# Four transformer layers with modulated attention and gated feed-forward blocks

A Trainium2 kernel in Tile, and a series of changes to it. Each change is traced through the code, then its result is given.

The kernel keeps the activations of 16 sequences of 256 tokens in SBUF as one `x` tile and applies four layers, each an attention step and a feed-forward step. In the layer 0 attention, `attend64` runs a software pipeline over 128 units (batch, head group, query half): TensorE makes scores, transposes and products, VectorE the maxima, ScalarE the exponentials, GPSIMD the normalisation. The hooks `early`, `behind`, `mid` and `after` advance `rotated_steps` generators, which project, rotate and normalise the queries and keys of later batches in six calls each. PSUM is split into small pools, and at `s == -1` the three-bank pool `ps_ropes` is closed in favour of `ps_rope` and `ps_big`. Slot releases, generated semaphores and `keep_in_program_order` order the work.

## The inputs

The reference program's inputs, by name, type and shape:

~~~text
L0_attn_x: float32 [16, 256, 128]
L0_attn_wqkv: float32 [3072, 128]
L0_attn_wo: float32 [128, 1024]
L0_attn_q_norm_w: float32 [64]
L0_attn_k_norm_w: float32 [64]
L0_ffn_Wg: float32 [8, 128]
L0_ffn_W1: float32 [8, 256, 128]
L0_ffn_b1: float32 [8, 256]
L0_ffn_W2: float32 [8, 256, 128]
L0_ffn_b2: float32 [8, 256]
L0_ffn_W3: float32 [8, 128, 256]
L0_ffn_b3: float32 [8, 128]
L0_c: float32 [16, 128]
L0_wmod: float32 [128, 768]
L1_attn_emb_weight: float32 [32, 16]
L1_attn_qkv_w: float32 [3072, 128]
L1_attn_o_w: float32 [128, 1024]
L1_ffn_Wq: float32 [128, 128]
L1_ffn_bq: float32 [128]
L1_ffn_Wk: float32 [128, 128]
L1_ffn_bk: float32 [128]
L1_ffn_Wv: float32 [128, 128]
L1_ffn_bv: float32 [128]
L1_ffn_Wo: float32 [128, 128]
L1_ffn_bo: float32 [128]
L1_ffn_gW: float32 [128, 8]
L1_ffn_gb: float32 [8]
L1_ffn_W1: float32 [8, 128, 256]
L1_ffn_b1: float32 [8, 256]
L1_ffn_W2: float32 [8, 256, 128]
L1_ffn_b2: float32 [8, 128]
L1_ffn_ln1_g: float32 [128]
L1_ffn_ln1_b: float32 [128]
L1_ffn_ln2_g: float32 [128]
L1_ffn_ln2_b: float32 [128]
L1_c: float32 [16, 128]
L1_wmod: float32 [128, 768]
L2_attn_qw: float16 [128, 128]
L2_attn_kw: float16 [128, 128]
L2_attn_vw: float16 [128, 128]
L2_attn_ow: float16 [128, 128]
L2_ffn_gate_w: float32 [16, 128]
L2_ffn_gate_b: float32 [16]
L2_ffn_We1: float32 [16, 128, 64]
L2_ffn_be1: float32 [16, 64]
L2_ffn_We2: float32 [16, 64, 128]
L2_ffn_be2: float32 [16, 128]
L2_ffn_We3: float32 [16, 128, 64]
L2_ffn_be3: float32 [16, 64]
L2_ffn_ws1: float32 [128, 128]
L2_ffn_bs1: float32 [128]
L2_ffn_ws2: float32 [128, 128]
L2_ffn_bs2: float32 [128]
L2_ffn_ws3: float32 [128, 128]
L2_ffn_bs3: float32 [128]
L2_c: float32 [16, 128]
L2_wmod: float32 [128, 768]
L3_attn_W_qkv: float32 [128, 384]
L3_attn_b_qkv: float32 [384]
L3_attn_W_out: float32 [128, 128]
L3_attn_b_out: float32 [128]
L3_ffn_W_r: float32 [128, 128]
L3_ffn_W_k: float32 [128, 128]
L3_ffn_W_v: float32 [128, 128]
L3_ffn_mu_r: float32 [128]
L3_ffn_mu_k: float32 [128]
L3_c: float32 [16, 128]
L3_wmod: float32 [128, 768]
~~~

## The kernel

This version passes the check below. Parts that the changes do not touch are left out, as marked.

~~~python
from contextlib import ExitStack
import numpy as np
import concourse.bass as bass
import concourse.tile as tile
from concourse import mybir
from concourse._compat import with_exitstack
F32 = mybir.dt.float32
F16 = mybir.dt.float16
BF16 = mybir.dt.bfloat16
AF = mybir.ActivationFunctionType
ALU = mybir.AluOpType
AX = mybir.AxisListType
PSUM = bass.MemoryType.PSUM
DRAM = bass.MemoryType.DRAM
P = 128
B, T = 16, 256
NT = B * T
BLK = 512
NBLK = NT // BLK
NTILE = NT // P
NH = 16
BIG = 1.0e30
MASKED = -(2.0**100)
_C_COLS = {}
_V_COLS = {}
SLOT = np.array([8 * c + 4 * i + j for c in range(2) for j in range(4) for i in range(2)])
def _rope_freqs(seq, n_dim):
    inv = (np.float32(1.0) / np.power(np.float32(10000.0), np.arange(0, n_dim, 2, dtype=np.float32) / np.float32(n_dim))).astype(np.float32)
    f = (np.arange(seq, dtype=np.float32)[:, None] * inv[None, :]).astype(np.float32).astype(np.float64)
    return np.cos(f).astype(np.float32), np.sin(f).astype(np.float32)
def _constants():
    parts = []
    def put(name, a):
        at = sum(p.shape[1] for p in parts)
        _C_COLS[name] = (at, at + a.shape[1])
        parts.append(np.ascontiguousarray(a, np.float32))
# ... lines 37 to 47 left out
    put("desc8", np.tile(np.arange(8, 0, -1.0), (P, 1)))
    put("desc16", np.tile(np.arange(16, 0, -1.0), (P, 1)))
    put("desc4", np.tile(np.arange(4, 0, -1.0), (P, 1)))
# ... lines 51 to 56 left out
    put("cos2", np.tile(np.concatenate([cf, np.zeros((8, T))]), (8, 1)))
    put("sin2", np.tile(np.concatenate([sf, np.ones((1, T)), np.zeros((7, T))]), (8, 1)))
# ... lines 59 to 70 left out
def _layout(d):
    def a(name):
        return np.asarray(d[name])
    def spread(m):
        wide = np.zeros((m.shape[0], NH, 16), m.dtype)
        wide[:, :, :8] = m.reshape(-1, NH, 8)[:, SLOT]
        return wide.reshape(-1, 2 * P)
    def chunks(m):
        return m.reshape(-1, P, m.shape[-1]).transpose(1, 0, 2).reshape(P, -1)
# ... lines 80 to 118 left out
    def vec(name, v):
        m = np.asarray(v).reshape(-1, P)
        _V_COLS[name] = (len(vecs), len(vecs) + len(m))
        vecs.extend(m)
    vec("b1_0", a("L0_ffn_b1"))
    vec("b2_0", a("L0_ffn_b2"))
    ones = np.tile(np.arange(16) == 8, NH).astype(np.float32)
# ... lines 126 to 143 left out
    return {k: np.ascontiguousarray(v) for k, v in o.items()}
def bc(ap, shape):
    return ap.to_broadcast(shape)
class _InOrder:
    def __init__(self, kernel, engine):
        self.kernel, self.engine = kernel, engine
    def __getattr__(self, name):
        f = getattr(self.engine, name)
        def run(*args, **kw):
            ins = f(*args, **kw)
            if self.kernel.strict_all:
                self.kernel.tc.keep_in_program_order(ins)
            return ins
        return run
class _Kernel:
    def __init__(self, ctx, tc, t, out):
        self.ctx, self.tc, self.nc, self.t, self.out = ctx, tc, tc.nc, t, out
        self.turn = 0
        self.strict = self.strict_all = False
        self.dve, self.act, self.gps = (_InOrder(self, e) for e in (tc.nc.vector, tc.nc.scalar, tc.nc.gpsimd))
    def pool(self, name, bufs, space=None, ctx=None):
        kw = {} if space is None else {"space": space}
        return (ctx or self.ctx).enter_context(self.tc.tile_pool(name=name, bufs=bufs, **kw))
    def big(self):
        ps = self.ps_big.tile([P, 1024], F32, tag="big", name="ps_big")
        return ps
    def bank(self):
        ps = self.ps_one.tile([P, 512], F32, tag="one", name="ps_one")
        return ps
    def evac(self, out, in_):
        self.turn += 1
        if self.turn % 2:
            self.nc.scalar.copy(out, in_)
        else:
            self.nc.vector.tensor_copy(out, in_)
    def mm(self, out, lhsT, rhs, start=True, stop=True, **kw):
        self.ordered(self.nc.tensor.matmul(out, lhsT, rhs, start=start, stop=stop, **kw))
    def turned(self, out, in_):
        self.ordered(self.nc.tensor.transpose(out, in_, self.c("ident")))
    def ordered(self, ins):
        if self.strict:
            self.tc.keep_in_program_order(ins)
    def c(self, name):
        lo, hi = _C_COLS[name]
        return self.cst[:, lo:hi]
    def v(self, name, i=0):
        lo, _ = _V_COLS[name]
        return self.vecs[:, lo + i : lo + i + 1]
    def load(self, name, pool, tag=None, dtype=F32, queue=None):
        src = self.t[name]
        s = pool.tile(list(src.shape), dtype, tag=tag or name, name="w_" + name)
        (queue or self.nc.sync).dma_start(out=s, in_=src)
        return s
    def tables(self):
        ins = self.nc.scalar.preload_act_table_set("natural_log_exp_and_others")
        if ins is not None:
            self.tc.keep_in_program_order(ins)
    def usual_banks(self, ctx):
        self.ps_big = self.pool("ps_big", 2, PSUM, ctx=ctx)
        self.ps_one = self.pool("ps_one", 4, PSUM, ctx=ctx)
    def setup(self):
# ... lines 205 to 210 left out
        self.x = keep.tile([P, NT], F32, tag="x", name="x")
# ... lines 212 to 216 left out
        self.eps5 = keep.tile([P, 1], F32, tag="eps5", name="eps5")
        nc.vector.memset(self.eps5, 1e-5)
        self.eps6 = keep.tile([P, 1], F32, tag="eps6", name="eps6")
# ... lines 220 to 223 left out
    def modulations(self, pool):
        nc = self.nc
        wm = pool.tile([P, 24 * P], F32, tag="wmod", name="wmod")
        for l in range(4):
            (nc.gpsimd, nc.sync)[l % 2].dma_start(out=wm[:, l * 6 * P : (l + 1) * 6 * P], in_=self.t["wmod"][:, l * 6 * P : (l + 1) * 6 * P])
        s = pool.tile([P, 4 * B], F32, tag="silu_c", name="silu_c")
# ... lines 230 to 234 left out
        m = self.keep.tile([P, 4, 6, B], F32, tag="mod", name="mod")
# ... lines 236 to 239 left out
        sg = pool.tile([P, 8, B], F32, tag="mod_sg", name="mod_sg")
        nc.vector.tensor_scalar(sg, ga, 0.0, 2.0, ALU.is_ge, ALU.mult)
        nc.vector.tensor_scalar(sg, sg, -1.0, None, ALU.add)
        ab = pool.tile([P, 8, B], F32, tag="mod_ab", name="mod_ab")
        nc.vector.tensor_mul(ab, ga, sg)
        nc.vector.scalar_tensor_tensor(ga, ab, 0.25, sg, ALU.max, ALU.mult)
        self.mods = [m[:, l] for l in range(4)]
    def normed(self, src):
        out = []
        for _ in self.normed_steps(src, out):
            pass
        return out[0]
    def normed_steps(self, src, out):
        ps = self.bank()
        self.mm(ps, self.c("mean"), src)
        xc = self.ln.tile([P, BLK], F32, tag="ln_xc", name="ln_xc")
        self.dve.tensor_sub(xc, src, ps)
        sq = self.ln.tile([P, BLK], F32, tag="ln_sq", name="ln_sq")
        self.act.activation(sq, xc, AF.Square)
        yield
        yield
        ps = self.bank()
        self.mm(ps, self.c("mean"), sq)
        self.act.activation(sq, ps, AF.Ln, bias=self.eps5)
        self.act.activation(sq, sq, AF.Exp, scale=-0.5)
        self.gps.tensor_mul(xc, xc, sq)
        out.append(xc)
        yield
        yield
    def modulated(self, blk, l, half, dst):
        for _ in self.modulated_steps(blk, l, half, dst):
            pass
    def modulated_steps(self, blk, l, half, dst):
        out = []
        yield from self.normed_steps(self.x[:, blk * BLK : (blk + 1) * BLK], out)
        n = out[0]
        m = self.mods[l]
        for i in range(2):
            b = 2 * blk + i
            d = dst(b)
            src = n[:, i * T : (i + 1) * T]
            if len(d.shape) == 3:
                src = src.rearrange("p (g s) -> p g s", s=d.shape[2])
            self.dve.tensor_scalar(
                d, src, m[:, 3 * half + 1, b : b + 1], m[:, 3 * half, b : b + 1], ALU.mult, ALU.add
            )
    def add_scaled(self, b, ps, gate):
        xb = self.x[:, b * T : (b + 1) * T]
        self.dve.scalar_tensor_tensor(xb, ps, gate, xb, ALU.mult, ALU.add)
    AHEAD = 2
    def attend64(self, D, wo, gates, causal, maxima, after, before=None, early=None, behind=None, mid=None, lead=0):
        units = B * 8
        held, E = [], {}
        def scores(u):
            b, g, qc = u // 8, u % 8 // 2, u % 2
            d = D[b]
            nk = (qc + 1) * P if causal else T
            S = self.big().rearrange("p (h k) -> p h k", k=T)[:, :, :nk]
            if causal:
                for j in range(2):
                    o = S[:, 2 * j : 2 * j + 2, nk - P :]
                    self.mm(o, self.ident16, bc(self.below16.unsqueeze(1), [P, 2, P]), skip_group_check=True)
            for ci in range(2):
                for j in range(2):
                    r = slice(64 * j, 64 * j + 64)
                    self.mm(
                        S[:, 2 * j + ci],
                        d["qT"][r, 2 * g + ci, qc * P : (qc + 1) * P],
                        d["kT"][r, 2 * g + ci, :nk],
                        start=not causal and ci == 0,
                        skip_group_check=True,
                    )
            e = self.att.tile([P, 4, T], F32, tag="E", name="E", bufs=3)[:, :, :nk]
            return u, e, maxima(g, qc, S, e)
        def exps(u, e, found):
            tot = self.sm.tile([P, 4], F32, tag="sm_tot", name="sm_tot", bufs=4)
            Z, neg, scale = found
            for i in range(4):
                self.act.activation(e[:, i], Z[:, i], AF.Exp, bias=neg[:, i : i + 1], scale=scale, accum_out=tot[:, i : i + 1])
            E[u] = e, tot
        def weights(u):
            e, tot = E[u]
            inv = self.sm.tile([P, 4], F32, tag="sm_inv", name="sm_inv", bufs=4)
            self.dve.reciprocal(inv, tot)
            self.gps.tensor_mul(e, e, bc(inv.unsqueeze(2), list(e.shape)))
        def turn(u):
            b, qc = u // 8, u % 2
            d = D[b]
            e, _ = E.pop(u)
            if qc == 0:
                first = [0, P if causal else 0]
                d["PT"] = [self.att.tile([P, 4, T - f], F32, tag=f"PT{kc}", name=f"PT{kc}") for kc, f in enumerate(first)]
            for kc in range(qc + 1 if causal else 2):
                first = kc * P if causal else 0
                ps = self.bank()
                for i in range(4):
                    self.turned(ps[:, i * P : (i + 1) * P], e[:, i, kc * P : (kc + 1) * P])
                self.copy(not causal or qc == 0, d["PT"][kc][:, :, qc * P - first : (qc + 1) * P - first], ps.rearrange("p (h q) -> p h q", q=P))
        def products(b, g, PT):
            d = D[b]
            if g == 0:
                d["attT"] = self.att.tile([P, 8, T], F32, tag="attT", name="attT", bufs=1)
            ps = self.bank()
            for ci in range(2):
                for kc in range(2):
                    q0 = kc * P if causal else 0
                    for j in range(2):
                        h = 2 * (2 * g + ci) + j
                        o = ps[64 * j : 64 * j + 64, ci * T : (ci + 1) * T]
                        self.mm(o[:, q0:], d["v"][kc][:, 64 * h : 64 * h + 64], PT[kc][:, 2 * j + ci, :], start=kc == 0, stop=kc == 1)
            self.copy(g % 2 == 0, d["attT"][:, 2 * g : 2 * g + 2, :], ps.rearrange("p (c q) -> p c q", q=T))
            if g == 3:
                held.append(lambda: project(b))
        def project(b):
            ps = self.bank()
            attT = D.pop(b)["attT"]
            for ch in range(8):
                self.mm(ps[:, :T], wo[:, ch * P : (ch + 1) * P], attT[:, ch, :], start=ch == 0, stop=ch == 7)
            self.add_scaled(b, ps[:, :T], gates[:, b : b + 1])
        none = lambda s: None
        before, early, behind = before or none, early or none, behind or none
        self.strict, self.strict_all = True, mid is not None
        for s in range(-lead, units + self.AHEAD + 1):
            before(s)
            now, held = held, []
            early(s)
            u = s - self.AHEAD
            if 0 <= u < units:
                turn(u)
                if u % 2:
                    held.append(lambda b=u // 8, g=u % 8 // 2, PT=D[u // 8]["PT"]: products(b, g, PT))
            behind(s)
            if not mid and 0 <= s - 1 < units:
                weights(s - 1)
            found = scores(s) if 0 <= s < units else None
            if not mid and found:
                exps(*found)
            if mid and 0 <= s - 1 < units:
                weights(s - 1)
            for f in now:
                f()
            if mid:
                mid(s)
            if mid and found:
                exps(*found)
            after(s)
        while held:
            now, held = held, []
            for f in now:
                f()
        self.strict = self.strict_all = False
    def copy(self, vector, out, in_):
        (self.dve.tensor_copy if vector else self.act.copy)(out, in_)
    def layer0_attn(self):
        nc = self.nc
        self.tables()
        wqkv = self.load("a0_qkv", self.w, tag="wqkv")
        wo = self.load("a0_o", self.w, tag="wo")
        self.f0 = ExitStack()
        one = self.pool("f0_one", 1, ctx=self.f0)
        self.h0 = one.tile([P, NT], F32, tag="h", name="h")
        self.comb0 = one.tile([P, NTILE, 8], F32, tag="comb", name="comb")
        self.wg0 = self.load("f0_g", self.w)
        with ExitStack() as ctx:
            self.ps_one = self.pool("ps_three", 3, PSUM, ctx=ctx)
            first = ExitStack()
            self.ps_rope = self.pool("ps_ropes", 3, PSUM, ctx=first)
            one = self.pool("a0_one", 1, ctx=ctx)
            two = self.pool("a0_two", 2, ctx=ctx)
            self.att = two
            self.ln = self.pool("a0_ln", 1, ctx=ctx)
            nw = one.tile([P, 2, 2, 32], F32, tag="a0_nw", name="a0_nw")
# ... lines 412 to 414 left out
            cw = one.tile([P, 2, 2, 2, 32], F32, tag="a0_cw", name="a0_cw")
            sw = one.tile([P, 2, 2, 2, 32], F32, tag="a0_sw", name="a0_sw")
# ... lines 417 to 425 left out
            nc.vector.tensor_scalar(sw[:, :, 0], sw[:, :, 0], 0.125, None, ALU.mult)
            self.ident16 = self.half_copy(one, "ident")
            self.below16 = self.half_copy(one, "below")
            hbs, D, others, turns = {}, {}, [], {}
            def norm(blk):
                hb = hbs[blk] = two.tile([P, BLK], F32, tag="hb", name="hb")
                yield from self.modulated_steps(blk, 0, 0, lambda b: hb[:, (b % 2) * T : (b % 2 + 1) * T])
            def tokens(b, s):
                return hbs[b // 2][:, b % 2 * T + s * P : b % 2 * T + (s + 1) * P]
            def rotate(r):
                b, s, a, n = r // 8, r % 8 // 4, r % 4 // 2, r % 2
                if r % 8 == 0:
                    D[b] = {k: two.tile([P, 8, T], F32, tag=k, name=k) for k in ("qT", "kT")}
                    D[b]["v"] = [two.tile([P, 1024], F32, tag=f"v{i}", name=f"v{i}") for i in range(2)]
                dst = D[b]["kT" if a else "qT"][:, 4 * n : 4 * n + 4, s * P : (s + 1) * P]
                w = wqkv[:, a * 1024 + n * 512 : a * 1024 + (n + 1) * 512]
                return self.rotated_steps(two, tokens(b, s), w, cw[:, s, a], sw[:, s, a], dst, n)
            def turn_on(r):
                if r in turns:
                    next(turns[r], None)
            def early(s):
                turn_on(s + 9)
                turn_on(s + 12)
            def behind(s):
                turn_on(s + 12)
            def mid(s):
                r = s + 13
                turn_on(r - 4)
                if s == -1:
                    first.close()
                    self.ps_rope = self.pool("ps_rope", 1, PSUM, ctx=ctx)
                    self.ps_big = self.pool("ps_big", 2, PSUM, ctx=ctx)
                if r < 8 * B:
                    turns.pop(r - 8, None)
                    turns[r] = rotate(r)
                    turn_on(r)
            def after(s):
                turn_on(s + 11)
                b, i = divmod(s + 5, 8)
                if s % 2 and 0 <= b < B:
                    n, t = divmod(i // 2, 2)
                    self.values(tokens(b, t), n, wqkv, D[b]["v"][t])
                if s % 16 == 9 and s // 16 + 2 < NBLK:
                    others.append(norm(s // 16 + 2))
                if s % 16 == 4 and s >= 20:
                    others.append(self.logits0(s // 16 - 1))
                if s == 8 * B - 10:
                    others.append(self.gates0(0, 24, one))
                for g in others:
                    next(g, None)
            def maxima(g, qc, S, e):
                neg = self.sm.tile([P, 4], F32, tag="sm_neg", name="sm_neg", bufs=4)
                self.dve.tensor_reduce(neg, S, AX.X, ALU.max, negate=True)
                return S, neg, 1.0
            for _ in norm(0):
                pass
            self.attend64(D, wo, self.mods[0][:, 2, :], True, maxima, after, early=early, behind=behind, mid=mid, lead=13)
    def values(self, h, n, wqkv, v):
        ps = self.bank()
        self.mm(ps, h, wqkv[:, 2048 + n * 512 : 2048 + (n + 1) * 512])
        self.act.copy(v[:, n * 512 : (n + 1) * 512], ps)
    def rotated_steps(self, pool, h, w, cw, sw, dst, turn):
        ps = self.ps_rope.tile([P, 512], F32, tag="rope", name="ps_rope")
        self.mm(ps, h, w)
        yield
        r = pool.tile([P, 8, 64], F32, tag="r_r", name="r_r", bufs=5)
        self.dve.tensor_mul(r, ps.rearrange("p (h d) -> p h d", d=64), bc(cw.rearrange("p a d -> p (a d)").unsqueeze(1), [P, 8, 64]))
        swapped = pool.tile([P, 512], F32, tag="r_t", name="r_t")
        t = swapped.rearrange("p (h a d) -> p h a d", a=2, d=32)
        x = ps.rearrange("p (h a d) -> p h a d", a=2, d=32)
        for a in range(2):
            self.dve.tensor_mul(t[:, :, a, :], x[:, :, 1 - a, :], bc(sw[:, a, :].unsqueeze(1), [P, 8, 32]))
        self.gps.tensor_add(r, r, swapped.rearrange("p (h d) -> p h d", d=64))
        yield
        sq = pool.tile([P, 512], F32, tag="r_sq", name="r_sq")
        self.act.activation(sq, ps, AF.Square)
        yield
        ss = self.sm.tile([P, 8], F32, tag="r_ss", name="r_ss", bufs=6)
        self.dve.tensor_reduce(ss, sq.rearrange("p (h d) -> p h d", d=64), AX.X, ALU.add)
        self.act.activation(ss, ss, AF.Ln, bias=self.eps6, scale=1.0 / 64)
        self.act.activation(ss, ss, AF.Exp, scale=-0.5)
        yield
        self.gps.tensor_mul(r, r, bc(ss.unsqueeze(2), [P, 8, 64]))
        yield
        flat = r.rearrange("p h d -> p (h d)")
# ... lines 511 to 515 left out
    def gate_logits(self, h, wg, ne, pool, bias=None):
        ps = self.bank()
        for i in range(NTILE):
            self.mm(ps[:, i * ne : (i + 1) * ne], h[:, i * P : (i + 1) * P], wg)
        g = pool.tile([P, NTILE, ne], F32, tag="g_log", name="g_log")
        pv = ps[:, : NTILE * ne].rearrange("p (t e) -> p t e", e=ne)
        if bias is None:
            self.nc.vector.tensor_copy(g, pv)
        else:
            self.nc.vector.tensor_add(g, pv, bc(bias.unsqueeze(1), [P, NTILE, ne]))
        return g
    def gate_softmax(self, g, n, ne, pool):
        nc = self.nc
        m = pool.tile([P, n], F32, tag="g_m", name="g_m")
        nc.vector.tensor_reduce(m, g, AX.X, ALU.max)
        nc.vector.tensor_sub(g, g, bc(m.unsqueeze(2), [P, n, ne]))
        nc.scalar.activation(g, g, AF.Exp)
        nc.vector.tensor_reduce(m, g, AX.X, ALU.add)
        nc.vector.reciprocal(m, m)
        nc.vector.tensor_mul(g, g, bc(m.unsqueeze(2), [P, n, ne]))
    def top1(self, g, n, ne, pool, tag, drop=False):
        m = pool.tile([P, n], F32, tag=tag + "_m", name=tag + "_m")
        hot = pool.tile([P, n, ne], F32, tag=tag + "_hot", name=tag + "_hot")
        at = pool.tile([P, n], F32, tag="t_at", name="t_at")
        self.dve.tensor_reduce(m, g, AX.X, ALU.max)
        self.dve.tensor_tensor(hot, g, bc(m.unsqueeze(2), [P, n, ne]), ALU.is_equal)
        self.dve.tensor_mul(hot, hot, bc(self.c(f"desc{ne}").unsqueeze(1), [P, n, ne]))
        self.dve.tensor_reduce(at, hot, AX.X, ALU.max)
        desc = bc(self.c(f"desc{ne}").unsqueeze(1), [P, n, ne])
        self.dve.tensor_tensor(hot, desc, bc(at.unsqueeze(2), [P, n, ne]), ALU.is_equal)
        if drop:
            gf = g.rearrange("p n e -> p (n e)")
            self.dve.scalar_tensor_tensor(gf, hot.rearrange("p n e -> p (n e)"), -BIG, gf, ALU.mult, ALU.add)
        return m, hot
    def weight_rows(self, blk, comb, ne, pool):
        ps = self.bank()
        for i in range(4):
            self.turned(ps[:ne, i * P : (i + 1) * P], comb[:, 4 * blk + i, :])
        wT = pool.tile([ne, BLK], F32, tag="wT", name="wT")
        self.nc.scalar.copy(wT, ps[:ne, :])
        return wT
    def layer0_ffn(self):
# ... lines 558 to 562 left out
        with ExitStack() as ctx:
# ... lines 564 to 570 left out
            for blk in range(NBLK):
# ... lines 572 to 574 left out
                for e in range(8):
                    wb = self.bank()
                    self.mm(wb, self.sel8[:, e * P : (e + 1) * P], wT)
                    for f in range(2):
# ... lines 579 to 582 left out
                        s = two.tile([P, BLK], F32, tag="s", name="s")
                        nc.scalar.activation(s, gv[:, :BLK], AF.Silu, bias=self.v("b1_0", c))
                        nc.vector.scalar_tensor_tensor(s, gv[:, BLK:], self.v("b2_0", c), s, ALU.add, ALU.mult)
                        hw = two.tile([P, BLK], F32, tag="hw", name="hw")
# ... lines 587 to 593 left out
    def logits0(self, blk):
        h = self.h0[:, blk * BLK : (blk + 1) * BLK]
        yield from self.modulated_steps(blk, 0, 1, lambda b: h[:, b % 2 * T : (b % 2 + 1) * T])
        yield
        ps = self.bank()
        for i in range(4):
            self.mm(ps[:, i * 8 : (i + 1) * 8], h[:, i * P : (i + 1) * P], self.wg0)
        self.dve.tensor_copy(self.comb0[:, 4 * blk : 4 * blk + 4, :], ps[:, :32].rearrange("p (t e) -> p t e", e=8))
    def gates0(self, t0, n, pool):
        g = self.comb0[:, t0 : t0 + n, :]
        m1, h1 = self.top1(g, n, 8, pool, "t1", drop=True)
        yield
        m2, h2 = self.top1(g, n, 8, pool, "t2")
        self.dve.tensor_sub(m2, m2, m1)
        self.act.activation(m2, m2, AF.Exp)
        yield
        self.dve.tensor_scalar(m1, m2, 1.0, None, ALU.add)
        self.dve.reciprocal(m1, m1)
        self.dve.tensor_mul(m2, m2, m1)
        self.dve.tensor_mul(h1, h1, bc(m1.unsqueeze(2), [P, n, 8]))
        self.dve.tensor_mul(h2, h2, bc(m2.unsqueeze(2), [P, n, 8]))
        self.dve.tensor_add(g, h1, h2)
    def layer1_attn(self):
        nc = self.nc
        self.tables()
        wqkv = self.load("a1_qkv", self.w, tag="wqkv")
        wo = self.load("a1_o", self.w, tag="wo")
        with ExitStack() as ctx:
            self.usual_banks(ctx)
            one = self.pool("a1_one", 1, ctx=ctx)
            bias = one.tile([P, NH, 384], F32, tag="bias", name="bias")
            self.relative_bias(bias)
            two = self.pool("a1_two", 2, ctx=ctx)
            self.ln = self.att = two
            hbs = {}
            def norm(blk):
                hb = hbs[blk] = two.tile([P, BLK], F32, tag="hb", name="hb")
                yield from self.modulated_steps(blk, 1, 0, lambda b: hb[:, (b % 2) * T : (b % 2 + 1) * T])
            def prepare(b, d):
                d["qT"] = two.tile([P, 8, T], F32, tag="qT", name="qT")
                d["kT"] = two.tile([P, 8, T], F32, tag="kT", name="kT")
                d["v"] = [two.tile([P, 1024], F32, tag=f"v{s}", name=f"v{s}") for s in range(2)]
                h = hbs[b // 2][:, b % 2 * T : (b % 2 + 1) * T]
                for c0 in range(0, 8, 2):
                    for a, dst, scale in ((0, d["qT"], -0.125), (1, d["kT"], 1.0)):
                        ps = self.bank()
                        for ch in range(2):
                            o = a * 1024 + (c0 + ch) * P
                            self.mm(ps[:, ch * T : (ch + 1) * T], wqkv[:, o : o + P], h)
                        nc.scalar.activation(dst[:, c0 : c0 + 2, :], ps.rearrange("p (c q) -> p c q", q=T), AF.Copy, scale=scale)
                        if a == 1:
                            s, n = divmod(c0 // 2, 2)
                            self.values(h[:, s * P : (s + 1) * P], n, wqkv, d["v"][s])
                        yield
            def maxima(g, qc, S, e):
                neg = self.sm.tile([P, 4], F32, tag="sm_neg", name="sm_neg", bufs=4)
                off = 0 if qc else P
                for i in range(4):
                    nc.vector.tensor_tensor_reduce(
                        e[:, i], S[:, i], bias[:, 4 * g + i, off : off + T], 1.0, BIG, ALU.add, ALU.min, neg[:, i : i + 1]
                    )
                return e, neg, -1.0
            D, ready, norms = {}, {}, {}
            def run(g):
                for _ in g:
                    pass
            def before(s):
                b, i = divmod(s, 8)
                if i == 0 and b < B:
                    run(ready.pop(b))
                    if b % 2 == 0 and b + 2 < B:
                        norms[b // 2 + 1] = norm(b // 2 + 1)
                    if b + 1 < B:
                        if b % 2 == 1:
                            run(norms.pop((b + 1) // 2))
                        D[b + 1] = {}
                        ready[b + 1] = prepare(b + 1, D[b + 1])
            def after(s):
                for g in list(norms.values()) + list(ready.values()):
                    next(g, None)
            run(norm(0))
            D[0] = {}
            ready[0] = prepare(0, D[0])
            self.attend64(D, wo, self.mods[1][:, 2, :], False, maxima, after, before=before)
    def relative_bias(self, bias):
        nc = self.nc
        with ExitStack() as ctx:
            pool = self.pool("rb", 2, ctx=ctx)
            dram = self.pool("rb_dram", 1, DRAM, ctx=ctx)
            hot = self.load("hot", pool)
            emb = self.load("a1_emb", pool)
            ps = self.bank()
            self.mm(ps[:NH, :], emb, hot)
            vec = pool.tile([NH, 512], F32, tag="rb_vec", name="rb_vec")
            nc.vector.tensor_scalar(vec, ps[:NH, :], -1.0, None, ALU.mult)
            d = dram.tile([NH, 512], F32, tag="rb_d", name="rb_d")
            nc.sync.dma_start(out=d, in_=vec)
            for h0 in range(0, NH, 4):
                turned = pool.tile([P, 4, 384], F32, tag="rb_t", name="rb_t")
                for h in range(4):
                    row = d[h0 + h : h0 + h + 1, 0:1]
                    src = bass.AP(tensor=row.tensor, offset=row.offset, ap=[[1, P], [1, 384]])
                    nc.sync.dma_start(out=turned[:, h, :], in_=src)
                for h in range(4):
                    ps = self.bank()
                    self.mm(ps[:, :384], self.c("flip"), turned[:, h, :])
                    self.evac(bias[:, h0 + h, :], ps[:, :384])
    LEAD = 2
    def spaces8(self, pool, nt, ctx):
        nc = self.nc
        self.ps_max = self.pool("ps_max", 1, PSUM, ctx=ctx)
        self.ps_exp = self.pool("ps_exp", 1, PSUM, ctx=ctx)
        self.ps_out = self.pool("ps_out", 2, PSUM, ctx=ctx)
        self.ps_one = self.pool("ps_two", 2, PSUM, ctx=ctx)
        self.v8, self.m8 = [], []
        for n in range(2):
            v = pool.tile([P, nt, NH, 32], F32, tag=f"v8_{n}", name=f"v8_{n}")
            m = pool.tile([P, nt, 4 * P], F32, tag=f"m8_{n}", name=f"m8_{n}")
# ... lines 712 to 717 left out
        self.ident16 = pool.tile([P, P], BF16, tag="ident16", name="ident16")
        nc.vector.tensor_copy(self.ident16, self.c("ident"))
    def half_copy(self, pool, name):
        m = pool.tile([P, P], BF16, tag="half_" + name, name="half_" + name)
        self.nc.vector.tensor_copy(m, self.c(name))
        return m
    def projected8(self, w, hb, biases, out):
        for a in range(2):
            o = self.att.tile([P, 2, BLK], F32, tag=f"q8_{a}", name=f"q8_{a}")
            out.append(o)
            for c in range(2):
                ps = self.bank()
                self.mm(ps, w[:, (2 * a + c) * P : (2 * a + c + 1) * P], hb)
                self.nc.scalar.activation(o[:, c], ps, AF.Identity, bias=self.v(biases[a], c))
                yield
    def unit8(self, qk, hb, at, tok, wv, bias):
        q, k = (x[:, :, tok] for x in qk)
        self.units8.append(dict(q=q, k=k, hb=hb[:, tok], wv=wv, dst=at[:, tok], bias=bias, whole=(hb, at)))
    def attend8(self, nt, group, prepare, finish, scale, causal=False, masks=(None, None)):
        nc = self.nc
        half = self.c("half")
        NQ = nt * P
# ... lines 740 to 751 left out
        U = self.units8 = []
# ... lines 753 to 755 left out
        def step(g):
            try:
                next(g)
                return True
            except StopIteration:
                return False
        def run(g):
            while step(g):
                pass
        def prepared(blk):
            return prepare(blk, lambda: cycle >= (blk - 1) * group * per)
        def start_unit(u):
            blk, i = divmod(u, group)
            if i == 0:
                run(ready.pop(blk))
                if blk + 1 < NBLK:
                    ready[blk + 1] = prepared(blk + 1)
            d = U[u]
            km = d["km"] = self.att.tile([P, 2, 2, NQ], F32, tag="km", name="km")
            for i in range(2):
                nc.gpsimd.tensor_scalar(km[:, :, i, :], d["k"], half[:, i : i + 1], 0.0, ALU.mult, ALU.add)
        def less_maxima(u):
            d = U[u]
            M = self.m8[u % 2]
            qm = d["qm"] = self.att.tile([P, 2, 2, NQ], F32, tag="qm", name="qm")
            for i in range(2):
                ps = self.bank()[:, : 2 * NQ].rearrange("p (c q) -> p c q", q=NQ)
                for t in range(nt):
                    for c in range(2):
                        m = M[:, t, (2 * c + i) * P : (2 * c + i + 1) * P]
                        self.turned(ps[:, c, t * P : (t + 1) * P], m)
                nc.vector.scalar_tensor_tensor(qm[:, :, i, :], d["q"], half[:, i : i + 1], ps, ALU.mult, ALU.add)
        def values(u):
            d = U[u]
            pv = self.bank()
            for t in range(nt):
                self.mm(pv[:, t * P : (t + 1) * P], d["hb"][:, t * P : (t + 1) * P], d["wv"])
            for t in range(nt):
                nc.scalar.copy(self.v8[u % 2][:, t, :, :8], pv[:, t * P : (t + 1) * P].rearrange("p (h d) -> p h d", d=8))
        def weighted(u, x, E):
# ... lines 796 to 798 left out
            if nt == 1 or t == then[0][1]:
                out = self.ps_out.tile([P, 512], F32, tag="out", name="ps_out")
# ... lines 801 to 813 left out
            if t == then[-1][1]:
                if "oT" not in d:
                    d["oT"] = self.att.tile([P, 2, 2, NQ], F32, tag="oT", name="oT", bufs=1)
# ... lines 817 to 819 left out
        def leave(u):
            d = U[u]
            yield
            a = self.att.tile([P, nt, NH, 8], F32, tag="a8", name="a8", bufs=1)
            for t in range(nt):
# ... lines 825 to 828 left out
                inv = self.sm.tile([P, NH, 1], F32, tag="inv8", name="inv8")
# ... lines 830 to 846 left out
        for cycle in range(-lead, units * per):
# ... lines 848 to 854 left out
            if live_m:
# ... lines 856 to 858 left out
                Sm = self.ps_max.tile([P, 1024], F32, tag="max", name="ps_max").rearrange("p (j c i k) -> p j c i k", j=2, c=len(cs), i=2)
# ... lines 860 to 867 left out
            if live_e:
# ... lines 869 to 871 left out
                Se = self.ps_exp.tile([P, 1024], F32, tag="exp", name="ps_exp").rearrange("p (j c i q) -> p j c i q", j=2, c=len(xcs), i=2)
# ... lines 873 to 887 left out
            if live_e:
                if xj0 == 0:
                    e["E"] = self.att.tile([P, 4, len(xcs), 2, NQ], F32, tag="E8", name="E8", bufs=3)
                E = e["E"][:, xj0 : xj0 + 2, :, :, q0:]
                nc.scalar.activation(E, Se[:, :, :, :, q0:], AF.Exp, scale=scale)
                if causal:
                    D = e["E"][:, xj0 : xj0 + 2, :, :, q0 : q0 + P].rearrange("p j c i q -> p (j c i) q")
# ... lines 895 to 912 left out
    def layer1_ffn(self):
# ... lines 914 to 920 left out
        with ExitStack() as ctx:
            one = self.pool("f1_one", 1, ctx=ctx)
            xf = one.tile([P, NT], F32, tag="xf", name="xf")
            gb = one.tile([P, 8], F32, tag="gb", name="gb")
            nc.gpsimd.dma_start(out=gb, in_=self.t["f1_gb"].to_broadcast([P, 8]))
            gg = one.tile([P, B], F32, tag="gg", name="gg")
            go = one.tile([P, B], F32, tag="go", name="go")
            nc.vector.tensor_scalar(gg, m[:, 5, :], self.v("i1_ln2_g"), None, ALU.mult)
            nc.vector.tensor_scalar(go, m[:, 5, :], self.v("i1_ln2_b"), None, ALU.mult)
            with ExitStack() as c2:
# ... lines 931 to 934 left out
                def prepare(blk, free):
                    hb = two.tile([P, BLK], F32, tag="hb", name="hb", bufs=3)
                    yield from self.modulated_steps(blk, 1, 1, lambda b: hb[:, (b % 2) * T : (b % 2 + 1) * T])
                    while not free():
                        yield
                    qk = []
                    yield from self.projected8(wi, hb, ("i1_bq", "i1_bk"), qk)
                    at = two.tile([P, BLK], F32, tag="at", name="at", bufs=3)
                    for i in range(2):
                        self.unit8(qk, hb, at, slice(i * T, (i + 1) * T), wi[:, 4 * P : 5 * P], self.v("i1_bv"))
                def finish(blk, hb, at):
                    ps = self.bank()
                    self.mm(ps, wi[:, 5 * P :], at)
                    r = two.tile([P, BLK], F32, tag="r", name="r")
                    nc.vector.scalar_tensor_tensor(r, ps, self.v("i1_bo"), hb, ALU.add, ALU.add)
                    yield
                    out = []
                    yield from self.normed_steps(r, out)
                    nc.vector.tensor_scalar(
                        xf[:, blk * BLK : (blk + 1) * BLK], out[0], self.v("i1_ln1_g"), self.v("i1_ln1_b"), ALU.mult, ALU.add
                    )
# ... lines 956 to 961 left out
            gs = one.tile([P, NTILE, 8], F32, tag="gs", name="gs")
# ... lines 963 to 967 left out
            for blk in range(NBLK):
# ... lines 969 to 971 left out
                for e in range(8):
                    wb = self.bank()
                    self.mm(wb, self.sel8[:, e * P : (e + 1) * P], wT)
                    for f in range(2):
# ... lines 976 to 978 left out
                        s = two.tile([P, BLK], F32, tag="s", name="s")
# ... lines 980 to 983 left out
                r = two.tile([P, BLK], F32, tag="r", name="r")
# ... lines 985 to 992 left out
    def layer2_attn(self):
        nc = self.nc
        w16 = self.load("a2_w", self.w, tag="wqkv", dtype=F16)
        w = self.w.tile([P, 10 * P], F32, tag="wo", name="a2_w32")
        nc.vector.tensor_copy(w, w16)
        self.tables()
        with ExitStack() as ctx:
# ... lines 1000 to 1004 left out
            def prepare(blk, free):
                hb = two.tile([P, BLK], F32, tag="hb", name="hb", bufs=3)
                yield from self.modulated_steps(blk, 2, 0, lambda b: hb[:, (b % 2) * T : (b % 2 + 1) * T])
                while not free():
                    yield
                qk = []
                yield from self.turned8(w, hb, qk)
                at = two.tile([P, BLK], F32, tag="at", name="at", bufs=3)
                for i in range(2):
                    self.unit8(qk, hb, at, slice(i * T, (i + 1) * T), w[:, 8 * P : 9 * P], None)
            def finish(blk, hb, at):
                ps = self.bank()
                self.mm(ps, w[:, 9 * P :], at)
                for i in range(2):
                    b = 2 * blk + i
                    self.add_scaled(b, ps[:, i * T : (i + 1) * T], self.mods[2][:, 2, b : b + 1])
                yield
            self.attend8(2, 2, prepare, finish, 1.0 / 11.3125, True, (below, None))
    def turned8(self, w, hb, out):
        nc = self.nc
        for a in range(2):
            o = self.att.tile([P, 2, BLK], F32, tag=f"q8_{a}", name=f"q8_{a}")
            out.append(o)
            for c in range(2):
                t = self.att.tile([P, BLK], F32, tag="rot_t", name="rot_t")
# ... lines 1030 to 1041 left out
    def layer2_ffn(self):
# ... lines 1043 to 1049 left out
        with ExitStack() as ctx:
# ... lines 1051 to 1055 left out
            gb = one.tile([P, 16], F32, tag="gb", name="gb")
            nc.gpsimd.dma_start(out=gb, in_=self.t["f2_gb"].to_broadcast([P, 16]))
            h = one.tile([P, NT], F32, tag="h", name="h")
# ... lines 1059 to 1062 left out
            g = one.tile([P, NTILE, 16], F32, tag="g_sc", name="g_sc")
            nc.vector.tensor_add(g, orig, bc(gb.unsqueeze(1), [P, NTILE, 16]))
            NG = NTILE * 4
            gc = one.tile([P, NTILE, 16], F32, tag="g_cp", name="g_cp")
# ... lines 1067 to 1069 left out
            m2 = one.tile([P, NG], F32, tag="q2_m", name="q2_m")
# ... lines 1071 to 1085 left out
            for blk in range(NBLK):
# ... lines 1087 to 1089 left out
                for c in range(9):
# ... lines 1091 to 1096 left out
                    s = two.tile([P, BLK], F32, tag="s", name="s")
# ... lines 1098 to 1101 left out
                    if c < 8:
                        wb = self.bank()
                        self.mm(wb, sel16[:, c * P : (c + 1) * P], wT)
                        hw = two.tile([P, BLK], F32, tag="hw", name="hw")
# ... lines 1106 to 1109 left out
                for i in range(2):
                    b = 2 * blk + i
                    t = two.tile([P, T], F32, tag="t", name="t")
# ... lines 1113 to 1117 left out
    def layer3_attn(self):
# ... lines 1119 to 1123 left out
        G, C = 32, 8
        with ExitStack() as ctx:
# ... lines 1126 to 1130 left out
            h = one.tile([P, G, B, C], F32, tag="h3", name="h3")
# ... lines 1132 to 1135 left out
            def prepare(blk, free):
                hb = hf[:, blk * BLK : (blk + 1) * BLK]
                while not free():
                    yield
                qk = []
                yield from self.projected8(w, hb, ("a3_bq", "a3_bk"), qk)
                at = two.tile([P, BLK], F32, tag="at", name="at", bufs=3)
                for i in range(4):
                    tok = slice(i * P, (i + 1) * P)
                    self.unit8(qk, hb, at, tok, w[:, 4 * P : 5 * P], self.v("a3_bv"))
            def finish(blk, hb, at):
                ps = self.bank()
                self.mm(ps, wo, at)
                t = two.tile([P, 4, B, C], F32, tag="t3", name="t3")
                nc.scalar.activation(t.rearrange("p g t s -> p (g t s)"), ps, AF.Identity, bias=self.v("a3_bo"))
                nc.vector.tensor_mul(t, t, bc(m[:, 2, :].unsqueeze(1).unsqueeze(3), [P, 4, B, C]))
                for i in range(4):
                    xg = xv[:, 4 * blk + i]
                    nc.gpsimd.tensor_add(xg, xg, t[:, i])
                yield
            self.attend8(1, 4, prepare, finish, 8**-0.5, False, (steps, stepsT))
    def layer3_ffn(self):
# ... lines 1158 to 1160 left out
        with ExitStack() as ctx:
# ... lines 1162 to 1165 left out
            om = one.tile([P, 2], F32, tag="om", name="om")
            for i, k in enumerate(("mu_r", "mu_k")):
                nc.vector.tensor_scalar(om[:, i : i + 1], self.v(k), -1.0, 1.0, ALU.mult, ALU.add)
            for blk in range(NBLK):
                h = two.tile([P, 2, T + 1], F32, tag="h3f", name="h3f")
# ... lines 1171 to 1174 left out
                for i, k in enumerate(("mu_r", "mu_k")):
                    t = two.tile([P, 2, T], F32, tag=f"mix_t{i}", name=f"mix_t{i}")
# ... lines 1177 to 1181 left out
                r = two.tile([P, BLK], F32, tag="r", name="r")
# ... lines 1183 to 1185 left out
                k = two.tile([P, BLK], F32, tag="k", name="k")
# ... lines 1187 to 1195 left out
    def store(self):
        for b in range(NBLK):
            self.nc.sync.dma_start(out=self.out[:, b * BLK : (b + 1) * BLK], in_=self.x[:, b * BLK : (b + 1) * BLK])
STEPS = [f"layer{l}_{k}" for l in range(4) for k in ("attn", "ffn")]
@with_exitstack
def tile_kernel(ctx, tc, t, out):
    k = _Kernel(ctx, tc, t, out)
    k.setup()
    for step in STEPS:
        getattr(k, step)()
    k.store()
def kernel(**inputs):
# ... lines 1208 to 1213 left out
    for name, a in laid.items():
        arrays[f"in_{name}"] = a
        t[name] = nc.dram_tensor(f"in_{name}", a.shape, mybir.dt.from_np(a.dtype), kind="ExternalInput").ap()
    out = nc.dram_tensor("outT", (P, NT), F32, kind="ExternalOutput").ap()
# ... lines 1218 to 1222 left out
~~~

## The check

Each version is built for the chip and then run in the instruction-level simulator with its race detector on. The run must end, and the outputs must be finite and agree with the reference within bounds. A version can fail by a data race (a PSUM bank conflict among them), a semaphore race, a deadlock, NaN or inf, wrong values, a read of memory that it has not written, or a refusal by the build. The simulator fills memory that was never written with NaN and refuses most reads of bytes that still belong to an earlier tile. Tile gives a tile its slot at its first write; tiles of one tag take their slots in the order in which the code first writes them, while other ready work may be reordered; a deadlock over slots is found when the kernel is built.

## Change 1, to the kernel above

~~~diff
--- before.py
+++ after.py
@@ -287,7 +287,7 @@
         xb = self.x[:, b * T : (b + 1) * T]
         self.dve.scalar_tensor_tensor(xb, ps, gate, xb, ALU.mult, ALU.add)
     AHEAD = 2
-    def attend64(self, D, wo, gates, causal, maxima, after, before=None, early=None, behind=None, mid=None, lead=0):
+    def attend64(self, D, wo, gates, causal, maxima, after, before=None, early=None, mid=None, lead=0):
         units = B * 8
         held, E = [], {}
         def scores(u):
@@ -357,7 +357,7 @@
                 self.mm(ps[:, :T], wo[:, ch * P : (ch + 1) * P], attT[:, ch, :], start=ch == 0, stop=ch == 7)
             self.add_scaled(b, ps[:, :T], gates[:, b : b + 1])
         none = lambda s: None
-        before, early, behind = before or none, early or none, behind or none
+        before, early = before or none, early or none
         self.strict, self.strict_all = True, mid is not None
         for s in range(-lead, units + self.AHEAD + 1):
             before(s)
@@ -368,7 +368,6 @@
                 turn(u)
                 if u % 2:
                     held.append(lambda b=u // 8, g=u % 8 // 2, PT=D[u // 8]["PT"]: products(b, g, PT))
-            behind(s)
             if not mid and 0 <= s - 1 < units:
                 weights(s - 1)
             found = scores(s) if 0 <= s < units else None
@@ -444,13 +443,15 @@
                 if r in turns:
                     next(turns[r], None)
             def early(s):
-                turn_on(s + 9)
-                turn_on(s + 12)
-            def behind(s):
                 turn_on(s + 12)
             def mid(s):
                 r = s + 13
-                turn_on(r - 4)
+                turn_on(r - 5)
+                turn_on(r - 1)
+                b, i = divmod(s + 5, 8)
+                if s % 2 and 0 <= b < B:
+                    n, t = divmod(i // 2, 2)
+                    self.values(tokens(b, t), n, wqkv, D[b]["v"][t])
                 if s == -1:
                     first.close()
                     self.ps_rope = self.pool("ps_rope", 1, PSUM, ctx=ctx)
@@ -461,10 +462,7 @@
                     turn_on(r)
             def after(s):
                 turn_on(s + 11)
-                b, i = divmod(s + 5, 8)
-                if s % 2 and 0 <= b < B:
-                    n, t = divmod(i // 2, 2)
-                    self.values(tokens(b, t), n, wqkv, D[b]["v"][t])
+                turn_on(s + 10)
                 if s % 16 == 9 and s // 16 + 2 < NBLK:
                     others.append(norm(s // 16 + 2))
                 if s % 16 == 4 and s >= 20:
@@ -479,7 +477,7 @@
                 return S, neg, 1.0
             for _ in norm(0):
                 pass
-            self.attend64(D, wo, self.mods[0][:, 2, :], True, maxima, after, early=early, behind=behind, mid=mid, lead=13)
+            self.attend64(D, wo, self.mods[0][:, 2, :], True, maxima, after, early=early, mid=mid, lead=13)
     def values(self, h, n, wqkv, v):
         ps = self.bank()
         self.mm(ps, h, wqkv[:, 2048 + n * 512 : 2048 + (n + 1) * 512])
@@ -495,10 +493,10 @@
         x = ps.rearrange("p (h a d) -> p h a d", a=2, d=32)
         for a in range(2):
             self.dve.tensor_mul(t[:, :, a, :], x[:, :, 1 - a, :], bc(sw[:, a, :].unsqueeze(1), [P, 8, 32]))
-        self.gps.tensor_add(r, r, swapped.rearrange("p (h d) -> p h d", d=64))
         yield
         sq = pool.tile([P, 512], F32, tag="r_sq", name="r_sq")
         self.act.activation(sq, ps, AF.Square)
+        self.gps.tensor_add(r, r, swapped.rearrange("p (h d) -> p h d", d=64))
         yield
         ss = self.sm.tile([P, 8], F32, tag="r_ss", name="r_ss", bufs=6)
         self.dve.tensor_reduce(ss, sq.rearrange("p (h d) -> p h d", d=64), AX.X, ALU.add)
~~~

The `behind` hook goes, the rotation stages are spread anew over `early`, `mid` and `after`, `values` moves into `mid`, and the GPSIMD add moves one stage later. Two things are to be checked: whether each rotation's last read of its `ps_rope` tile is issued before the next rotation's matmul needs the single slot, and whether five `r_r` buffers cover each tile until its transposes.

Call a rotation k. Its matmul is issued in `mid(k - 13)`. The three DVE multiplies read `ps` in `early(k - 12)` through `turn_on(s + 12)`, and the `Square` reads it in `mid(k - 12)` through `turn_on(r - 1)`. Only below that line does the same `mid` reach `turns[r] = rotate(r)` and the next matmul. Each wait for the single `rope` slot is therefore for instructions issued earlier in the code. At `s == -1` the `Square` of rotation 11 also stands above `first.close()`, and rotation 12 draws from the new pool.

An `r_r` tile is first written in `early(k - 12)`. Calls four and five come in `after(k - 11)` and `after(k - 10)`, and the sixth, past `flat`, in `mid(k - 8)` through `turn_on(r - 5)`. When `early(s)` writes tile s + 12, `mid(s - 1)` has finished rotation s + 7. Tiles s + 8 to s + 11 are live: four and the new one make exactly `bufs=5`. The moved `tensor_add` still precedes the multiply by `ss` in the fifth call.

Verdict: it passes the check.

Result: the version passed the check.

## Change 2, on top of change 1

~~~diff
--- before.py
+++ after.py
@@ -287,7 +287,7 @@
         xb = self.x[:, b * T : (b + 1) * T]
         self.dve.scalar_tensor_tensor(xb, ps, gate, xb, ALU.mult, ALU.add)
     AHEAD = 2
-    def attend64(self, D, wo, gates, causal, maxima, after, before=None, early=None, mid=None, lead=0):
+    def attend64(self, D, wo, gates, causal, maxima, after, before=None, early=None, behind=None, mid=None, lead=0):
         units = B * 8
         held, E = [], {}
         def scores(u):
@@ -498,7 +498,7 @@
         self.act.activation(sq, ps, AF.Square)
         self.gps.tensor_add(r, r, swapped.rearrange("p (h d) -> p h d", d=64))
         yield
-        ss = self.sm.tile([P, 8], F32, tag="r_ss", name="r_ss", bufs=6)
+        ss = self.sm.tile([P, 8], F32, tag="r_ss", name="r_ss")
         self.dve.tensor_reduce(ss, sq.rearrange("p (h d) -> p h d", d=64), AX.X, ALU.add)
         self.act.activation(ss, ss, AF.Ln, bias=self.eps6, scale=1.0 / 64)
         self.act.activation(ss, ss, AF.Exp, scale=-0.5)
~~~

`attend64` gains an optional `behind` parameter, and the `r_ss` tile drops its own `bufs=6` for the default of `self.sm`. Two things are to be checked: whether the default depth of `self.sm` covers every `r_ss` tile from its reduce to the multiply one step later, and whether the rotation stages all run without any call of `behind` in the loop.

The reduce of rotation k writes `ss` in `after(k - 11)` through `turn_on(s + 11)`; `Ln` and `Exp` follow in place. GPSIMD multiplies by it in `after(k - 10)` through `turn_on(s + 10)`. In one `after(s)` the reduce of s + 11 is printed above the multiply of s + 10, so with two slots the slot it needs is freed by the multiply of s + 9, issued earlier in `after(s - 1)`. The depth is set in lines not printed, so take the smallest pool, one slot. The DVE reduce then waits for the multiply on GPSIMD, another engine with its own instruction stream. That multiply needs the `Exp` of `after(s - 1)` and follows the `weights` multiply and the `tensor_add` of `mid(s)`; all of their inputs are issued above the reduce. The wait ends at any depth.

The body of `attend64` never names `behind`, and `layer0_attn` does not pass it. A rotation is called in `mid(k - 13)`, `early(k - 12)`, `mid(k - 12)`, `after(k - 11)`, `after(k - 10)` and `mid(k - 8)`: six calls for five printed yields, so the part past `flat` runs.

Verdict: it passes the check.

Result: the version passed the check.

## Change 3, on top of change 2

~~~diff
--- before.py
+++ after.py
@@ -287,7 +287,7 @@
         xb = self.x[:, b * T : (b + 1) * T]
         self.dve.scalar_tensor_tensor(xb, ps, gate, xb, ALU.mult, ALU.add)
     AHEAD = 2
-    def attend64(self, D, wo, gates, causal, maxima, after, before=None, early=None, behind=None, mid=None, lead=0):
+    def attend64(self, D, wo, gates, causal, maxima, after, before=None, early=None, mid=None, lead=0):
         units = B * 8
         held, E = [], {}
         def scores(u):
@@ -443,6 +443,9 @@
                 if r in turns:
                     next(turns[r], None)
             def early(s):
+                turn_on(s + 9)
+                turn_on(s + 12)
+            def behind(s):
                 turn_on(s + 12)
             def mid(s):
                 r = s + 13
~~~

The `behind` parameter is removed again, `early` now also calls `turn_on(s + 9)`, and a local function `behind` is defined in `layer0_attn`. Two things are to be checked: whether the first writes to the `qT` and `kT` tiles of a new `D[b]` come after the last `scores` reads of `D[b - 2]`, and whether every rotation stage runs though nothing calls `behind`.

The sixth call of rotation 8b first writes `qT` of `D[b]`. It now falls in `early(8b - 9)` through `turn_on(s + 9)`, while the last unit of `D[b - 2]` is u = 8b - 9, whose `scores` come later in that step. Both `qT` slots are held, by b - 2 and b - 1, so the write waits for those matmuls. `dst` is SBUF, which TensorE cannot write, and the Trainium skill ("Trainium Architecture — The Big Picture") gives each engine its own stream. On PE, `turn(8b - 11)` stands in front of `scores(8b - 9)`; its `e` was weighted in step 8b - 10, and its two banks fit beside the one that the 512 values of `dst` fill, three in `ps_three`. The matmuls run and free the slot. `kT` starts with rotation 8b + 2, in `early(8b - 7)`.

Rotation k is called in `mid(k - 13)`, `early(k - 12)`, `mid(k - 12)`, `after(k - 11)`, `after(k - 10)` and `early(k - 9)`. Six calls pass five yields; `next(turns[r], None)` accepts the seventh in `mid(k - 8)`.

Verdict: it passes the check.

Result: the version passed the check.

## Change 4, on top of change 1

This one passes the check and is taken as given; a later change starts from it.

~~~diff
--- before.py
+++ after.py
@@ -498,7 +498,7 @@
         self.act.activation(sq, ps, AF.Square)
         self.gps.tensor_add(r, r, swapped.rearrange("p (h d) -> p h d", d=64))
         yield
-        ss = self.sm.tile([P, 8], F32, tag="r_ss", name="r_ss", bufs=6)
+        ss = self.sm.tile([P, 8], F32, tag="r_ss", name="r_ss")
         self.dve.tensor_reduce(ss, sq.rearrange("p (h d) -> p h d", d=64), AX.X, ALU.add)
         self.act.activation(ss, ss, AF.Ln, bias=self.eps6, scale=1.0 / 64)
         self.act.activation(ss, ss, AF.Exp, scale=-0.5)
~~~

## Change 5, on top of change 1

~~~diff
--- before.py
+++ after.py
@@ -443,6 +443,9 @@
                 if r in turns:
                     next(turns[r], None)
             def early(s):
+                turn_on(s + 9)
+                turn_on(s + 12)
+            def behind(s):
                 turn_on(s + 12)
             def mid(s):
                 r = s + 13
~~~

`early` gains a call `turn_on(s + 9)` ahead of `turn_on(s + 12)`, and a local function `behind` with its own `turn_on(s + 12)` is defined. Two things are to be checked: whether all rotation stages run in order though `attend64` takes no `behind`, and whether the first write to `qT` of a new `D[b]` comes after the last `scores` read of `D[b - 2]`.

Rotation k starts in `mid(k - 13)` and is resumed in `early(k - 12)`, `mid(k - 12)`, `after(k - 11)`, `after(k - 10)` and `early(k - 9)`. These six calls pass the five printed yields in order. A seventh, in `mid(k - 8)`, meets the default of `next(turns[r], None)`. `attend64` receives `early=early, mid=mid`; the index of the uncalled `behind` is already served by `turn_on(r - 1)`, since r - 1 is s + 12.

Take b = 2. Rotation 16 makes its sixth call, the first write to `D[2]["qT"]`, in `early(7)`. `scores(7)`, the last to read `D[0]["qT"]`, follows in the same step. The two slots belong to `D[0]` and `D[1]`, so the write waits for the release after `scores(7)`. That write goes to SBUF and so is not on PE. PE still has `turn(5)` to do, with `e` weighted in step 6 and two of the three `ps_three` banks, beside one bank's worth of `dst`. Then `scores(7)` runs without needing the waiting write, the slot is freed, and the order holds.

Verdict: it passes the check.

Result: the version passed the check.

## Change 6, on top of change 1

~~~diff
--- before.py
+++ after.py
@@ -446,12 +446,7 @@
                 turn_on(s + 12)
             def mid(s):
                 r = s + 13
-                turn_on(r - 5)
-                turn_on(r - 1)
-                b, i = divmod(s + 5, 8)
-                if s % 2 and 0 <= b < B:
-                    n, t = divmod(i // 2, 2)
-                    self.values(tokens(b, t), n, wqkv, D[b]["v"][t])
+                turn_on(r - 4)
                 if s == -1:
                     first.close()
                     self.ps_rope = self.pool("ps_rope", 1, PSUM, ctx=ctx)
~~~

In `mid`, the calls `turn_on(r - 5)` and `turn_on(r - 1)` and the block that calls `values` are replaced by `turn_on(r - 4)`. Two things are to be checked: whether every `D[b]["v"]` tile is written before `products` reads it, and whether the remaining calls carry each `rotated_steps` past its `ps_rope` reads before that slot is needed again, and on to its writes of `dst`.

The deleted block held `self.values(tokens(b, t), n, wqkv, D[b]["v"][t])`. `D` is created below the unprinted lines of `layer0_attn`, and `rotate` only allocates the `v` tiles, so `products` is left reading tiles without a writer.

Rotation k is now called in `mid(k - 13)`, `early(k - 12)`, `after(k - 11)`, `after(k - 10)` and `mid(k - 9)`: five calls, ending before `flat`, so `dst` stays unwritten too. The third call, the `Square` of `ps`, has moved to `after(k - 11)`. Rotation 11's `Square` now comes in `after(0)` and reads its `ps_ropes` tile after `first.close()`, while rotation 12's matmul, in `mid(-1)`, writes to the new `ps_rope` pool on the same banks and has to wait for every user of the closed pool.

PE, kept in order, thus waits for that `Square` at rotation 12's matmul, with `scores(0)` behind it. ACT, also kept in order, has `exps` of unit 0 before the `Square` of `after(0)`, and those need `scores(0)`. The circle is closed while building, before any unwritten tile is read; layer 0 never releases `wqkv` and `wo` to layer 1's loads.

Verdict: it deadlocks.

Result: the version deadlocked.

~~~text
DeadlockException: Deadlock detected!
Tile w_a1_qkv_8296 (needed by I-8297, InstDMACopy from kernel.py::195) is waiting for a slot of tag 'wqkv' of pool 'weights' (bufs=1); all of that tag's slots are held by w_a0_qkv_139.
Tile w_a1_o_8298 (needed by I-8299, InstDMACopy from kernel.py::195) is waiting for a slot of tag 'wo' of pool 'weights' (bufs=1); all of that tag's slots are held by w_a0_o_141.
Tile w_f1_W1_14196 (needed by I-14197, InstDMACopy from kernel.py::195) is waiting for a slot of tag 'm1' of pool 'weights' (bufs=1); all of that tag's slots are held by w_f0_W1_6862.
Tile w_f1_W2_14198 (needed by I-14199, InstDMACopy from kernel.py::195) is waiting for a slot of tag 'm2' of pool 'weights' (bufs=1); all of that tag's slots are held by w_f0_W2_6864.
[cut]
~~~

## Change 7, on top of change 4

~~~diff
--- before.py
+++ after.py
@@ -493,6 +493,7 @@
         x = ps.rearrange("p (h a d) -> p h a d", a=2, d=32)
         for a in range(2):
             self.dve.tensor_mul(t[:, :, a, :], x[:, :, 1 - a, :], bc(sw[:, a, :].unsqueeze(1), [P, 8, 32]))
+        self.gps.tensor_add(r, r, swapped.rearrange("p (h d) -> p h d", d=64))
         yield
         sq = pool.tile([P, 512], F32, tag="r_sq", name="r_sq")
         self.act.activation(sq, ps, AF.Square)
~~~

A GPSIMD `tensor_add` of `swapped` into `r` is inserted in the second stage of `rotated_steps`, ahead of the `yield`. Two things are to be checked: whether over all stages `r` receives `swapped` exactly as often as the rotary formula requires, and whether the `r_t` slot of `swapped` stays held until the last instruction that reads it.

In the second call `r` is set to `ps` times `cw`, and `swapped` to the other half of each head times `sw`. The inserted line makes `r` the sum of the two, which is the rotation. The third call still contains `self.gps.tensor_add(r, r, swapped.rearrange("p (h d) -> p h d", d=64))`, below the `Square`. It adds the same tile again, so `r` becomes `ps` times `cw` plus twice `swapped`. The version it starts from adds once.

The `r_t` tag has two slots. Rotation k writes `swapped` in `early(k - 12)`, and both adds read it by `mid(k - 12)`; the slot is wanted again only in `early(k - 10)`. It stays held, so both adds read true data and nothing blocks or races.

Nothing later removes the surplus. `sq` is taken from `ps`, not from `r`, so `ss` keeps its size and the fifth call scales the doubled term as it stands. Queries and keys of every batch carry it into `scores`, and the layer 0 attention weights are finite but wrong.

Verdict: it gives wrong values.

Result: the version gave wrong values.

~~~text
output 0 (16, 256, 128): relative error 3.710e-01 (under 2e-2 is asked for); farthest at (8, 175, 58): -91.13338470458984 for 1.3824043273925781
~~~
